# Per-graph processing of the final step: last feed-forward layernorm, residual and output layernorm moved to the vector engine, with stores per graph

A Trainium2 kernel in raw Bass, reviewed for correctness before it was run.

## The reference

~~~python
import numpy as np
import jax
import jax.numpy as jnp
def _softmax(x, axis=-1):
    return jax.nn.softmax(x, axis=axis)
def _gelu(x):
    return jax.nn.gelu(x, approximate=True)
def _silu(x):
    return jax.nn.silu(x)
def _sigmoid(x):
    return jax.nn.sigmoid(x)
def _layernorm(x, axis=-1, eps=1e-05):
    m = jnp.mean(x, axis=axis, keepdims=True)
    v = jnp.var(x, axis=axis, keepdims=True)
    return (x - m) / jnp.sqrt(v + eps)
def _scatter_add(tgt, idx, src, axis=0):
    return tgt.at[idx].add(src)
def _segment_sum(src, seg, n):
    return jax.ops.segment_sum(src, seg, n)
kernel_name = 'mk_adj_resnorm_d2_adj_r2_0e04cb'
def setup_inputs(seed: int=0):
    np.random.seed(seed)
    _w = jnp.asarray
    def _rec_inputs():
        import jax
        import jax.numpy as jnp
        _gk = jax.random.key(seed)
        x = -0.0002928 + 1 * jax.random.normal(jax.random.fold_in(_gk, 1), (64, 128, 256), jnp.float32)
        _w = (1.0 + jnp.arange(128, dtype=jnp.float32)) ** (-0.5)
        _w = _w / _w.mean()
        _pij = jnp.clip(0.0625 * _w[:, None] * _w[None, :], 0.0, 1.0)
        _a = jax.random.uniform(jax.random.fold_in(_gk, 2), (64, 128, 128)) < _pij
        _a = jnp.logical_or(_a, jnp.eye(128, dtype=bool))
        adj = _a.astype(jnp.int32)
        return (x, adj)
    x, adj = _rec_inputs()
    def _L0_gnn_setup():
        import jax, jax.numpy as jnp
        import numpy as np
        B, N, D = (8, 512, 256)
        NH = 8
        DK = D // NH
        key = jax.random.key(seed)
        ks = jax.random.split(key, 6)
        x = jax.random.normal(ks[0], (B, N, D), dtype=jnp.float32)
        adj = jax.random.randint(ks[1], (B, N, N), 0, 2, dtype=jnp.int32)
        adj = jnp.maximum(adj, jnp.eye(N, dtype=jnp.int32)[None])
        s = 1.0 / np.sqrt(D)
        Wq = jax.random.normal(ks[2], (D, D), dtype=jnp.float32) * s
        Wk = jax.random.normal(ks[3], (D, D), dtype=jnp.float32) * s
        Wv = jax.random.normal(ks[4], (D, D), dtype=jnp.float32) * s
        Wo = jax.random.normal(ks[5], (D, D), dtype=jnp.float32) * s
        return {'x': x, 'adj': adj, 'Wq': Wq, 'Wk': Wk, 'Wv': Wv, 'Wo': Wo}
    _L0_gnn_all = _L0_gnn_setup()
    _L0_gnn_in = {k: v for k, v in _L0_gnn_all.items() if k in ('Wq', 'Wk', 'Wv', 'Wo')}
    del _L0_gnn_all
    def _L1_gnn_setup():
        import jax, jax.numpy as jnp
        import numpy as np
        L = 3
        D = 256
        B, N = (8, 512)
        EPS = 1e-05
        def layernorm(x, gamma, beta):
            mu = jnp.mean(x, axis=-1, keepdims=True)
            var = jnp.var(x, axis=-1, keepdims=True)
            return (x - mu) * jax.lax.rsqrt(var + EPS) * gamma + beta
        key = jax.random.key(seed)
        ks = jax.random.split(key, 12)
        s = 1.0 / np.sqrt(D)
        node_features = jax.random.normal(ks[0], (B, N, D), dtype=jnp.float32)
        adjacency_matrix = jax.random.randint(ks[1], (B, N, N), 0, 2, dtype=jnp.int32)
        return {'node_features': node_features, 'adjacency_matrix': adjacency_matrix, 'attn_w': jax.random.normal(ks[2], (L, 2 * D), dtype=jnp.float32) * (1.0 / np.sqrt(2 * D)), 'attn_b': jax.random.normal(ks[3], (L,), dtype=jnp.float32) * 0.01, 'W1': jax.random.normal(ks[4], (L, D, 4 * D), dtype=jnp.float32) * s, 'b1': jnp.zeros((L, 4 * D), dtype=jnp.float32), 'W2': jax.random.normal(ks[5], (L, 4 * D, D), dtype=jnp.float32) * (1.0 / np.sqrt(4 * D)), 'b2': jnp.zeros((L, D), dtype=jnp.float32), 'g1': jnp.ones((L, D), dtype=jnp.float32), 'beta1': jnp.zeros((L, D), dtype=jnp.float32), 'g2': jnp.ones((L, D), dtype=jnp.float32), 'beta2': jnp.zeros((L, D), dtype=jnp.float32)}
    _L1_gnn_all = _L1_gnn_setup()
    _L1_gnn_in = {k: v for k, v in _L1_gnn_all.items() if k in ('attn_w', 'attn_b', 'W1', 'b1', 'W2', 'b2', 'g1', 'beta1', 'g2', 'beta2')}
    del _L1_gnn_all
    return {'x': x, 'adj': adj, 'L0_gnn_Wq': _L0_gnn_in['Wq'], 'L0_gnn_Wk': _L0_gnn_in['Wk'], 'L0_gnn_Wv': _L0_gnn_in['Wv'], 'L0_gnn_Wo': _L0_gnn_in['Wo'], 'L1_gnn_attn_w': _L1_gnn_in['attn_w'], 'L1_gnn_attn_b': _L1_gnn_in['attn_b'], 'L1_gnn_W1': _L1_gnn_in['W1'], 'L1_gnn_b1': _L1_gnn_in['b1'], 'L1_gnn_W2': _L1_gnn_in['W2'], 'L1_gnn_b2': _L1_gnn_in['b2'], 'L1_gnn_g1': _L1_gnn_in['g1'], 'L1_gnn_beta1': _L1_gnn_in['beta1'], 'L1_gnn_g2': _L1_gnn_in['g2'], 'L1_gnn_beta2': _L1_gnn_in['beta2']}
def reference(x, adj, L0_gnn_Wq, L0_gnn_Wk, L0_gnn_Wv, L0_gnn_Wo, L1_gnn_attn_w, L1_gnn_attn_b, L1_gnn_W1, L1_gnn_b1, L1_gnn_W2, L1_gnn_b2, L1_gnn_g1, L1_gnn_beta1, L1_gnn_g2, L1_gnn_beta2):
    import jax
    import jax.numpy as jnp
    def _L0_gnn_ref(x, adj, Wq, Wk, Wv, Wo):
        import jax, jax.numpy as jnp
        import numpy as np
        B, N, D = (8, 512, 256)
        NH = 8
        DK = D // NH
        b, n, d = x.shape
        sqrt_dk = jnp.asarray(np.sqrt(DK), dtype=x.dtype)
        def heads(t):
            return t.reshape(b, n, NH, DK).transpose(0, 2, 1, 3)
        q = heads(x @ Wq)
        k = heads(x @ Wk)
        v = heads(x @ Wv)
        scores = jnp.einsum('bhnd,bhmd->bhnm', q, k) / sqrt_dk
        mask = adj.astype(bool)[:, None]
        scores = jnp.where(mask, scores, -jnp.inf)
        attn = jax.nn.softmax(scores, axis=-1)
        out = jnp.einsum('bhnm,bhmd->bhnd', attn, v)
        out = out.transpose(0, 2, 1, 3).reshape(b, n, d)
        return jax.nn.relu(out) @ Wo
    def _L1_gnn_ref(node_features, adjacency_matrix, attn_w, attn_b, W1, b1, W2, b2, g1, beta1, g2, beta2):
        import jax, jax.numpy as jnp
        import numpy as np
        L = 3
        D = 256
        B, N = (8, 512)
        EPS = 1e-05
        def layernorm(x, gamma, beta):
            mu = jnp.mean(x, axis=-1, keepdims=True)
            var = jnp.var(x, axis=-1, keepdims=True)
            return (x - mu) * jax.lax.rsqrt(var + EPS) * gamma + beta
        n = adjacency_matrix.shape[-1]
        mask = adjacency_matrix.astype(jnp.float32) + jnp.eye(n, dtype=jnp.float32) > 0
        x = node_features
        d = x.shape[-1]
        for l in range(attn_w.shape[0]):
            si = x @ attn_w[l, :d]
            sj = x @ attn_w[l, d:]
            scores = si[:, :, None] + sj[:, None, :] + attn_b[l]
            scores = jnp.where(scores >= 0, scores, 0.2 * scores)
            scores = jnp.where(mask, scores, -jnp.inf)
            attn = jax.nn.softmax(scores, axis=-1)
            agg = jnp.einsum('bij,bjd->bid', attn, x)
            h = layernorm(x + agg, g1[l], beta1[l])
            ff = jax.nn.gelu(h @ W1[l] + b1[l], approximate=False) @ W2[l] + b2[l]
            x = layernorm(h + ff, g2[l], beta2[l])
        return x
    x = _layernorm(x + _L0_gnn_ref(x, adj, L0_gnn_Wq, L0_gnn_Wk, L0_gnn_Wv, L0_gnn_Wo), axis=-1)
    x = _layernorm(x + _L1_gnn_ref(x, adj, L1_gnn_attn_w, L1_gnn_attn_b, L1_gnn_W1, L1_gnn_b1, L1_gnn_W2, L1_gnn_b2, L1_gnn_g1, L1_gnn_beta1, L1_gnn_g2, L1_gnn_beta2), axis=-1)
    return x
_drawn_inputs = setup_inputs
def setup_inputs(seed=0):
    import zlib
    import numpy as np
    out = dict(_drawn_inputs(seed))
    spreads = {'L1_gnn_b1': (0.0, 0.1),
     'L1_gnn_b2': (0.0, 0.1),
     'L1_gnn_g1': (1.0, 0.2),
     'L1_gnn_beta1': (0.0, 0.1),
     'L1_gnn_g2': (1.0, 0.2),
     'L1_gnn_beta2': (0.0, 0.1)}
    factors = {'L1_gnn_attn_b': 64.0}
    for name, (base, spread) in spreads.items():
        noise = np.random.default_rng([zlib.crc32(name.encode()), seed]).standard_normal(out[name].shape)
        drawn = base * np.exp(spread * noise) if base else spread * noise
        out[name] = jnp.asarray(drawn.astype(out[name].dtype))
    for name, factor in factors.items():
        out[name] = (out[name] * factor).astype(out[name].dtype)
    return out
~~~

## The kernel before

This version passed the check below.

Parts that the change does not touch are left out, as marked.

~~~python
from contextlib import ExitStack
import concourse.bass as bass
from concourse import mybir
F32 = mybir.dt.float32
F32R = mybir.dt.float32r
I32 = mybir.dt.int32
ALU = mybir.AluOpType
ACT = mybir.ActivationFunctionType
P = 128
GROUP = 4
EPS = 1e-5
MASKED = -1e30
FFB = [0, 1, 2, 0, 1, 2, 0, 1]
START = 1
LOWEST = -3.0e38
def split_product(pe, out, w, x, w_of, x_of, ks=(0, 1)):
    terms = [(a, b, k) for k in ks for a, b in ((0, 0), (0, 1), (1, 0))]
    for n, (a, b, k) in enumerate(terms):
        last = pe.matmul(out, w_of(w[a], k), x_of(x[b], k), start=(n == 0 and k == 0),
                         stop=(n == len(terms) - 1 and k == 1))
    return last
def gnn_kernel(nc, x_in, xT_in, adj, Wq, Wk, Wv, Wo, attn_w, attn_b, W1, b1c, W2, b2, g1, g1c, beta1, beta1c, g2, beta2, out):
    B, N, D = x_in.shape
    L, _, F = W1.shape
    NH = 8
    DK = D // NH
    KT = D // P
    FT = F // P
    NG = B // GROUP
    TOK = GROUP * N
    T = L * NG
    SCALE = 1.0 / float(DK) ** 0.5
    assert N == P and KT == 2 and TOK == 512 and FT == 8 and NG % 2 == 0
    hist = nc.dram_tensor("hist", [T + NG, GROUP, N, D], F32).ap()
    mask_hist = nc.dram_tensor("mask_hist", [NG, GROUP, N, N], F32).ap()
# ... lines 36 to 38 left out
    def layer_of(t):
        l = t >> (NG.bit_length() - 1)
        return l if isinstance(l, int) else nc.s_assert_within(
            l, 0, L - 1, skip_runtime_bounds_check_because="t is a step, below L * NG")
    def block_of(dram, t):
        return dram[bass.ds(t, 1)].rearrange("o j p d -> p (o j) d")
    with ExitStack() as whole:
        def tensor_maker(ctx, stage=""):
            return lambda name, shape, dt=F32: ctx.enter_context(nc.sbuf_tensor(stage + name, shape, dt))
        def sem_maker(ctx):
            return lambda *names: [ctx.enter_context(nc.semaphore(n)) for n in names]
        sb, sems = tensor_maker(whole), sem_maker(whole)
        ps = whole.enter_context(nc.psum_tensor("ps", [P, 8, 512], F32))
# ... lines 52 to 65 left out
        XW = D + 2
# ... lines 67 to 80 left out
        def load_step(e, t, par, half):
            e.wait_ge(stored[par], START + 16 * (half + 1))
            e.dma_start(gx[par][:, :, 0:D], block_of(hist, t)).then_inc(g_ld[par], 16)
            l = layer_of(t)
            e.dma_start(aw[par][:].rearrange("p a d -> p (a d)"),
                        attn_w[bass.ds(l, 1), :].to_broadcast([P, 2 * D])).then_inc(g_ld[par], 16)
            e.dma_start(ab[par][:], attn_b[bass.ds(l, 1)].rearrange("(a o) -> a o", o=1).to_broadcast([P, 1])).then_inc(m_ld[par], 16)
            e.dma_start(gmask[par][:], block_of(mask_hist, t & (NG - 1))).then_inc(m_ld[par], 16)
        fence_dve = sb("fence_dve", [P, 192])
        holds = {"dve": 0, "pool": 0}
        fence_pool = sb("fence_pool", [P, 192])
        def hold_dve(e, sem, value):
            e.wait_ge(sem, value)
            n = holds["dve"] = holds["dve"] + 1
            e.memset(fence_dve[:, n:n + 1], 0.0)
        def hold_pool(e, sem, value):
            e.wait_ge(sem, value)
            n = holds["pool"] = holds["pool"] + 1
            e.tensor_tensor(fence_pool[:, n:n + 1], half_neg[:, 0:1], half_neg[:, 0:1], ALU.add)
        def layernorm_on_pool(e, chain, n0, stats, inv, y, dest, done=None):
            e.tensor_tensor(inv[:, 0, :], stats[:, :, 1], eps[:], ALU.add).then_inc(chain, 1)
            e.tensor_scalar(inv[:, 1, :], stats[:, :, 0], -1.0, None, ALU.mult).then_inc(chain, 1)
            e.wait_ge(chain, n0 + 1)
            e.tensor_tensor(inv[:, 2, :], inv[:, 0, :], half_neg[:], ALU.pow).then_inc(chain, 1)
            e.wait_ge(chain, n0 + 3)
            e.tensor_tensor(inv[:, 3, :], inv[:, 1, :], inv[:, 2, :], ALU.mult).then_inc(chain, 1)
            hold_pool(e, chain, n0 + 4)
            for j in range(GROUP):
                last = e.tensor_scalar(dest[:, j, :], y[:, j, 0:D], inv[:, 2, j:j + 1], inv[:, 3, j:j + 1],
                                       ALU.mult, ALU.add)
            last.then_inc(chain if done is None else done, 1)
        def ln_group(e, t, par):
            e.wait_ge(mv_out, t + 1)
            layernorm_on_pool(e, ln_chain, 4 * t, mv[par], inv, y[par], xo[par], ln_out)
            e.wait_ge(ln_out, START + t + 1)
        with ExitStack() as ctx:
# ... lines 117 to 150 left out
            S = ps[:, 0:4, 0:2 * N]
            WO = ps[:, 0, 0:D]
            A = [ps[:, 4, :], ps[:, 5, :]]
            PB = [ps[:, 6, :], ps[:, 7, :]]
# ... lines 155 to 169 left out
            def _(e):
                def load(t, par):
                    e.dma_start(xl[par][:], block_of(x_g, t)).then_inc(x_ld[par], 16)
                    e.dma_start(adjl[par][:], block_of(adj_g, t)).then_inc(x_ld[par], 16)
                def load_xT(t):
                    e.dma_start(xT_raw[:].rearrange("p k n -> p (k n)"),
# ... lines 176 to 180 left out
                def load_constants():
                    for n, c in ((0, g1), (1, beta1), (3, g2), (4, beta2)):
                        e.dma_start(affine[:, :, n, :], on_all(c)).then_inc(const_ld, 16)
                    e.dma_start(b2_rows[:], on_all(b2)).then_inc(const_ld, 16)
                    for cols, c in ((b1_cols, b1c), (g1_cols, g1c), (beta1_cols, beta1c)):
                        e.dma_start(cols[:].rearrange("p l m -> p (l m)"), c).then_inc(const_ld, 16)
                load_xT(0)
                for n, w in ((0, Wq), (1, Wk)):
                    e.dma_start(w_raw[:, n], w.rearrange("(k p) n -> p k n", p=P)).then_inc(wa_ld[0], 16)
                e.dma_start(adjl[0][:], block_of(adj_g, 0)).then_inc(x_ld[0], 16)
                e.dma_start(xl[0][:], block_of(x_g, 0)).then_inc(x_ld[0], 16)
                e.wait_ge(xT_lo_out, 1)
                load_xT(1)
# ... lines 194 to 198 left out
                load_constants()
                def body(q, par, more, xT_more=True):
                    t = 2 * q + par
                    e.wait_ge(masks_made, 2 * (t + 1))
                    e.dma_start(block_of(mask_hist, t), mask1[par][:]).then_inc(mask1_st[par], 16)
                    if xT_more:
                        e.wait_ge(xT_lo_out, t + 3)
# ... lines 206 to 209 left out
                    if not isinstance(t, int) or t < NG - 1:
                        e.wait_ge(ln_out, START + t + 1)
                        e.dma_start(block_of(hist, t), xo[par][:]).then_inc(stored[par], 16)
                with e.Fori(0, NG // 2 - 2) as q:
                    for par in range(2):
# ... lines 215 to 222 left out
                for par in range(2):
                    e.wait_ge(mask1_st[par], START + 16 * (NG // 2))
            @block.gpsimd
            def _(e):
# ... lines 227 to 230 left out
                e.memset(eps[:], EPS)
                e.memset(half_neg[:], -0.5).then_inc(eye_made, 1)
                e.sem_inc(ln_out, START)
                e.wait_ge(eye_made, 2)
# ... lines 235 to 253 left out
                PARTS = [(k, slice(n * TOK // 2, (n + 1) * TOK // 2)) for k in range(KT) for n in range(2)]
# ... lines 255 to 270 left out
                def body(q, par, a1, a2):
# ... lines 272 to 280 left out
                    if isinstance(t, int) and t == NG - 1:
                        e.wait_ge(const_ld, 16 * 8)
                        e.tensor_tensor(affine[:, :, 2, :], affine[:, :, 1, :], b2_rows[:], ALU.add).then_inc(aff_set, 1)
                        return
                    e.wait_ge(stored[par], START + 16 * q)
# ... lines 286 to 415 left out
            def _(e):
                e.sem_inc(y_out, START)
                e.sem_inc(att_out, START)
                def split_weights(n):
                    pair = slice(2 * n, 2 * n + 2)
                    e.wait_ge(wa_ld[n], 32)
                    if n == 0:
# ... lines 423 to 425 left out
                        e.scalar_tensor_tensor(out=w_lo[:, 0], in0=w_raw[:, 0], scalar=-SCALE, in1=w_hi[:, 0].bitcast(F32),
                                               op0=ALU.mult, op1=ALU.subtract)
                        e.tensor_tensor(w_lo[:, 1], w_raw[:, 1], w_hi[:, 1].bitcast(F32), ALU.subtract).then_inc(wa_split, 1)
                        return
                    e.tensor_copy(w_hi[:, pair], w_raw[:, pair]).then_inc(wa_split, 1)
                    e.wait_ge(wa_split, 2 * n + 1)
                    e.tensor_tensor(w_lo[:, pair], w_raw[:, pair], w_hi[:, pair].bitcast(F32), ALU.subtract).then_inc(wa_split, 1)
                def masked_scores(i, t_, par, j):
                    if j == 0:
# ... lines 435 to 442 left out
                def statistics(i, par, j):
                    e.wait_ge(y_out, START + i + 1)
                    e.bn_stats(stats[:, j, :], y[par][:, j, :]).then_inc(bn_out, 1)
                    if j == GROUP - 1:
                        hold_dve(e, bn_out, i + 1)
# ... lines 448 to 450 left out
                def residual(q, i, par, j, before):
# ... lines 452 to 455 left out
                    e.wait_ge(wo_made, i + 1)
                    e.tensor_tensor(y[par][:, j, :], WO, xl[par][:, j, :], ALU.add).then_inc(y_out, 1)
                def body(q, par, a1, a2, before=True):
                    t = 2 * q + par
                    for j, i, _, (has2, t2, par2, j2) in graphs(q, par, a1):
# ... lines 461 to 475 left out
                        e.scalar_tensor_tensor(out=att[:].rearrange("p k n -> p (k n)"), in0=PB[0][:, 0:D], scalar=0.0,
                                               in1=rdenT[:].rearrange("p k n -> p (k n)"), op0=ALU.max, op1=ALU.mult).then_inc(att_out, 1)
                        e.wait_ge(att_out, START + i + 1)
                        e.tensor_copy(attT[0][:], att[:]).then_inc(attT_hi_out, 1)
                        e.wait_ge(attT_hi_out, i + 1)
                        e.tensor_tensor(attT[1][:], att[:], attT[0][:].bitcast(F32), ALU.subtract).then_inc(attT_lo_out, 1)
                        if has2:
                            masked_scores(i + 2, t2, par2, j2)
# ... lines 484 to 492 left out
        with ExitStack() as ctx:
            sb = tensor_maker(ctx, "gnn_")
            W = [sb("w1_hi", [P, KT, F], F32R), sb("w1_lo", [P, KT, F], F32R)]
            V = [[sb(f"w2_hi{i}", [P, FT, D], F32R), sb(f"w2_lo{i}", [P, FT, D], F32R)] for i in range(2)]
# ... lines 497 to 507 left out
            y1 = sb("res1", [P, GROUP, D])
            y2 = sb("res2", [P, GROUP, D])
            norm = sb("norm", [P, GROUP, D])
            n1 = sb("n1", [P, GROUP, D])
            hb = [sb(f"hb{i}", [P, GROUP, D]) for i in range(2)]
            hT = [sb("hT_hi", [P, KT, TOK], F32R), sb("hT_lo", [P, KT, TOK], F32R)]
            g = [sb("g_hi", [P, FT, TOK], F32R), sb("g_lo", [P, FT, TOK], F32R)]
            st1 = sb("st1", [P, GROUP, 6])
            st2 = sb("st2", [P, GROUP, 6])
            mv1 = sb("mv1", [P, GROUP, 2])
            mv2 = sb("mv2", [P, GROUP, 2])
            fin = [sb(f"fin{i}", [P, GROUP, D]) for i in range(2)]
            st3 = sb("st3", [P, GROUP, 6])
            mv3 = sb("mv3", [P, GROUP, 2])
            inv3 = sb("inv3", [P, 2, GROUP])
            affine3 = [sb(f"affine3_{i}", [P, 2, GROUP]) for i in range(2)]
            fin_ld = sems("fin_ld_even", "fin_ld_odd")
            out_stored = sems("out_stored_even", "out_stored_odd")
            fin_sum, bn3_out, mv3_out, ln3, norm3_out, fin_out = sems(
                "fin_sum", "bn3_out", "mv3_out", "ln3", "norm3_out", "fin_out")
            (w1_hi_set, w1_split, w2_hi_set, w2_split, x_ones, ff1_made, gelu_out, g_lo_out, pT_made, pT_out, agg_made, aij_out, sjT_made,
             u_out, bias_step, bias_out, exp_out, p_out, recip_out, y1_out, bn1_out, mv1_out, ln1, n1_out, hb_out,
             hT_made, hT_hi_out, hT_lo_out, ff2_made, y2_out, bn2_out, mv2_out, ln2, norm2_out, x_out) = sems(
                *("g_" + n for n in (
                    "w1_hi_set", "w1_split", "w2_hi_set", "w2_split", "x_ones", "ff1_made", "gelu_out", "g_lo_out", "pT_made", "pT_out",
                    "agg_made", "aij_out", "sjT_made", "u_out", "bias_step", "bias_out", "exp_out", "p_out",
                    "recip_out", "y1_out", "bn1_out", "mv1_out", "ln1", "n1_out", "hb_out", "hT_made", "hT_hi_out",
                    "hT_lo_out", "ff2_made", "y2_out", "bn2_out", "mv2_out", "ln2", "norm2_out", "x_out")))
            FF1 = [ps[:, i, :] for i in range(3)]
            FF2 = [ps[:, 3, 0:D], ps[:, 4, 0:D]]
            AGG = [ps[:, 5, :], ps[:, 6, :]]
            TB = ps[:, 7, :]
            shift, z = [TB[:, GROUP * i:GROUP * (i + 1)] for i in range(2)]
            e2 = TB
            HT = [TB, AGG[0]]
            FIRST = (L - 1) * NG
            def steps(e, body, peel_layer_end=False, peel_last_layer=False):
                pairs = NG // 2
                for l in range(L - 1):
                    with e.Fori(l * pairs, (l + 1) * pairs - peel_layer_end) as q:
                        for par in range(2):
                            body(q, par, 3, l, 0, 0)
                    if peel_layer_end:
                        for par in range(2):
                            body((l + 1) * pairs - 1, par, 3, l, 1 + par, 0)
                first = (L - 1) * pairs
                if peel_last_layer:
                    for par in range(2):
                        body(first, par, 3, L - 1, 0, 1 + par)
                with e.Fori(first + peel_last_layer, L * pairs - 2) as q:
                    for par in range(2):
                        body(q, par, 3, L - 1, 0, 3 if peel_last_layer else 0)
                for t in range(T - 4, T):
                    body(t // 2, t % 2, T - 1 - t, L - 1, 0, 3)
            def ahead(q, par, d):
                return 2 * q + (par + d), (par + d) % 2, q + (par + d) // 2
            block = ctx.enter_context(nc.Block())
            @block.sync
            def _(e):
                def load_fin(t, par):
                    e.dma_start(fin[par][:], block_of(hist, t - FIRST)).then_inc(fin_ld[par], 16)
                def load_ahead(q, par):
                    _, _, h1 = ahead(q, par, 1)
                    t3, p3, h3 = ahead(q, par, 3)
                    e.wait_ge(y1_out, GROUP * (2 * q + par + 2))
                    load_step(e, t3, p3, h3)
                def store_x(q, par):
                    t = 2 * q + par
                    e.wait_ge(x_out, t + 1)
                    e.dma_start(block_of(hist, t + NG), xo[par][:]).then_inc(stored[par], 16)
                def store_out(q, par):
                    t = 2 * q + par
                    n = t - FIRST
                    half = q - FIRST // 2
                    e.wait_ge(fin_out, START + n + 1)
                    e.dma_start(block_of(out_g, n), fin[par][:]).then_inc(out_stored[par], 16)
                    if not isinstance(q, int) or t + 2 < T:
                        e.wait_ge(out_stored[par], 16 * (half + 1))
                        load_fin(t + 2, par)
                e.wait_ge(ln_out, START + NG)
                e.dma_start(block_of(hist, NG - 1), xo[1][:]).then_inc(stored[1], 16)
                for t in range(2):
                    e.dma_start(fin[t][:], block_of(hist, t)).then_inc(fin_ld[t], 16)
                e.wait_ge(y1_out, GROUP)
                load_step(e, 2, 0, 1)
                pairs = NG // 2
                def pair_of_steps(q):
                    load_ahead(q, 1)
                    store_x(q, 0)
                    load_ahead(q + 1, 0)
                    store_x(q, 1)
                load_ahead(0, 0)
                with e.Fori(0, L - 1) as l:
                    pair_of_steps(l * pairs)
                    e.wait_ge(w1_split, 2 * (l + 1))
                    load_w1(e, l + 1)
                    pair_of_steps(l * pairs + 1)
                    e.wait_ge(w2_split, l + 1)
                    load_w2(e, l + 1)
                    with e.Fori(2, pairs) as p:
                        pair_of_steps(l * pairs + p)
                first = (L - 1) * pairs
                load_ahead(first, 1)
                with e.Fori(first + 1, L * pairs - 2) as q:
                    for par in range(2):
                        load_ahead(q, par)
                        store_out(q - 1, par)
                load_ahead(L * pairs - 2, 0)
                for t in range(T - 6, T):
                    store_out(t // 2, t % 2)
                for par in range(2):
                    e.wait_ge(stored[par], START + 16 * T // 2)
                    e.wait_ge(out_stored[par], 16 * NG // 2)
            @block.gpsimd
            def _(e):
                for par in range(2):
                    e.memset(x[par][:, :, D:XW], 1.0).then_inc(x_ones, 1)
                e.wait_ge(stored[1], START + 16 * (NG // 2 - 1))
                ln_group(e, NG - 1, 1)
                e.sem_inc(norm2_out, START)
                e.sem_inc(fin_out, START)
                e.sem_inc(norm3_out, START)
                e.wait_ge(aff_set, 1)
                def row(l, n):
                    return affine[:, bass.ds(l, 1), n, :].rearrange("p o d -> p (o d)")
                def ln_attention(t1, par1):
                    l = layer_of(t1)
                    if not isinstance(t1, int):
                        e.wait_ge(hT_made, 2 * t1)
                    e.wait_ge(mv1_out, t1 + 1)
# ... lines 638 to 647 left out
                def ln_ffn(t, par, half, last_layer):
# ... lines 649 to 655 left out
                    e.wait_ge(ln2, 5 * t + 5)
                    e.wait_ge(stored[par], START + 16 * (T // 2 if last_layer else half + NG // 2))
                    for j in range(GROUP):
                        ins = e.tensor_tensor(xo[par][:, j, :], norm[:, j, :], row(l, 4), ALU.add)
                    ins.then_inc(x_out, 1)
                    e.wait_ge(x_out, t + 1)
                def first_w2_lo():
                    hi, lo = V[0]
                    e.wait_ge(w2_hi_set, 1)
                    for m in range(FT):
                        ins = e.tensor_tensor(lo[:, m, :], w2_raw[:, m, :], hi[:, m, :].bitcast(F32), ALU.subtract)
                    ins.then_inc(w2_split, 1)
                def final_sum(t, par, half):
                    e.wait_ge(fin_ld[par], 16 * (half - FIRST // 2 + 1))
                    for j in range(GROUP):
                        ins = e.tensor_tensor(fin[par][:, j, :], fin[par][:, j, :], xo[par][:, j, :], ALU.add)
                    ins.then_inc(fin_sum, 1)
                def final_factors(t1, par1, reused):
                    n = t1 - FIRST
                    e.wait_ge(mv3_out, n + 1)
                    e.tensor_tensor(inv3[:, 0, :], mv3[:, :, 1], eps[:], ALU.add).then_inc(ln3, 1)
                    if reused:
                        e.wait_ge(fin_out, START + n - 1)
                    e.wait_ge(ln3, 3 * n + 1)
                    e.tensor_tensor(affine3[par1][:, 0, :], inv3[:, 0, :], half_neg[:], ALU.pow).then_inc(ln3, 1)
                    e.tensor_scalar(inv3[:, 1, :], mv3[:, :, 0], -1.0, None, ALU.mult).then_inc(ln3, 1)
                    e.wait_ge(ln3, 3 * n + 3)
                    e.tensor_tensor(affine3[par1][:, 1, :], inv3[:, 1, :], affine3[par1][:, 0, :], ALU.mult).then_inc(norm3_out, 1)
                def body(q, par, more, layer, last_pair, final):
                    if more >= 1:
                        t1, p1, _ = ahead(q, par, 1)
                        ln_attention(t1, p1)
                    if final >= 2:
                        t1, p1, _ = ahead(q, par, -1)
                        final_factors(t1, p1, final == 3)
                    ln_ffn(2 * q + par, par, q, final >= 1)
                    if final >= 1:
                        final_sum(2 * q + par, par, q)
                first_w2_lo()
                ln_attention(0, 0)
                steps(e, body, peel_layer_end=True, peel_last_layer=True)
                final_factors(T - 1, 1, True)
            @block.tensor
            def _(e):
                def probs_T(t1):
                    e.wait_ge(p_out, t1 + 1)
                    for j in range(GROUP):
                        mm = e.transpose(TB[:, j * N:(j + 1) * N], e1[:, j, :], ident[:])
                    mm.then_inc(pT_made, 1)
                def aggregate(t1, par1, j):
                    if j == 0:
                        e.wait_ge(pT_out, t1 + 1)
                    if j >= 2:
                        e.wait_ge(y1_out, GROUP * t1 + j - 1)
                    e.matmul(AGG[j % 2][:, 0:XW], pT[:, j, :], x[par1][:, j, :], start=True, stop=True).then_inc(agg_made, 1)
                def spread_sj(t2):
# ... lines 712 to 716 left out
                def transpose_h(t1):
                    e.wait_ge(n1_out, t1 + 1)
                    for k in range(KT):
                        for j in range(GROUP):
                            mm = e.transpose(HT[k][:, j * N:(j + 1) * N], n1[:, j, k * P:(k + 1) * P], ident[:])
                        mm.then_inc(hT_made, 1)
                def ffn2(t, j, more, layer):
                    W2 = V[layer % 2]
                    e.wait_ge(y2_out, START + GROUP * t + (j - 1 if j >= 2 else 0))
# ... lines 726 to 735 left out
                    mm.then_inc(ff2_made, 1)
                def body(q, par, more, layer, last_pair, final):
                    t = 2 * q + par
                    t1, p1, _ = ahead(q, par, 1)
# ... lines 740 to 773 left out
            def _(e):
# ... lines 775 to 785 left out
                def hT_hi(t1):
                    l = layer_of(t1)
                    for k in range(KT):
# ... lines 789 to 791 left out
                        e.activation(HT[k], HT[k], ACT.Identity, bias=shift, scale=gain).then_inc(hT_hi_out, 1)
                def final_norm(t0, par):
                    e.wait_ge(norm3_out, START + t0 - FIRST + 1)
                    for j in range(GROUP):
                        ins = e.activation(fin[par][:, j, :], fin[par][:, j, :], ACT.Identity,
# ... lines 797 to 802 left out
                def split_w2_hi(l):
                    e.wait_ge(w_ld, 32 * (l + 1))
                    e.copy(V[l % 2][0][:], w2_raw[:]).then_inc(w2_hi_set, 1)
                def body(q, par, more, layer, last_pair, final):
                    t = 2 * q + par
                    l = layer_of(t)
# ... lines 809 to 812 left out
                    for m in range(FT):
# ... lines 814 to 816 left out
                        e.activation(FF1[FFB[m]], FF1[FFB[m]], ACT.Gelu, bias=bias).then_inc(gelu_out, 1)
                    if more >= 2:
                        exps(t + 2)
                    if final == 3:
                        final_norm(t - 2, par)
                    if last_pair == 1:
                        split_w2_hi(layer + 1)
                    if last_pair == 2:
                        split_w1_hi(layer + 1)
                    if more >= 1:
                        hT_hi(t + 1)
                        if par == 0:
                            gelu_table(1)
                split_w1_hi(0)
                split_w2_hi(0)
                exps(0)
                copy_pT(0)
                exps(1)
                hT_hi(0)
                steps(e, body, peel_layer_end=True, peel_last_layer=True)
                final_norm(T - 2, 0)
                final_norm(T - 1, 1)
            @block.vector
            def _(e):
                def attention_sums(t2, par2, half2, j):
                    if j == 0:
                        e.wait_ge(g_ld[par2], 32 * (half2 + 1))
                        if not isinstance(t2, int) or t2:
                            e.wait_ge(sjT_made, t2)
                    for n, s in ((0, s_i), (1, s_j)):
                        ins = e.tensor_tensor_reduce(out=junk[:, j, n, :], in0=x[par2][:, j, 0:D], in1=aw[par2][:, n, :],
                                                     scale=1.0, scalar=0.0, op0=ALU.mult, op1=ALU.add,
                                                     accum_out=s[:, j:j + 1])
                    if j == GROUP - 1:
                        ins.then_inc(aij_out, 1)
                def masked_sums(t2, par2, half2):
                    e.wait_ge(m_ld[par2], 32 * (half2 + 1))
                    hold_dve(e, sjT_made, t2 + 1)
                    for j in range(GROUP):
                        ins = e.tensor_tensor_reduce(out=u[:, j, :], in0=TB[:, j * N:(j + 1) * N], in1=mask[par2][:, j, :],
                                                     scale=1.0, scalar=LOWEST, op0=ALU.add, op1=ALU.max,
                                                     accum_out=top[:, j:j + 1])
                    ins.then_inc(u_out, 1)
                def attention_shifts(t2, par2):
                    e.wait_ge(aij_out, t2 + 1)
                    e.wait_ge(u_out, t2 + 1)
                    e.tensor_scalar(shift, s_i[:], ab[par2][:, 0:1], None, ALU.add).then_inc(bias_step, 1)
                    e.wait_ge(bias_step, 3 * t2 + 1)
                    e.tensor_tensor(z, shift, top[:], ALU.add)
                    e.tensor_tensor(small[:, 0, :], shift, top[:], ALU.add).then_inc(bias_step, 1)
                    e.wait_ge(bias_step, 3 * t2 + 2)
                    e.scalar_tensor_tensor(out=small[:, 1, :], in0=z, scalar=0.2, in1=small[:, 0, :],
                                           op0=ALU.mult, op1=ALU.max).then_inc(bias_step, 1)
                    e.wait_ge(bias_step, 3 * t2 + 3)
                    e.tensor_tensor(small[:, 2, :], shift, small[:, 1, :], ALU.subtract)
                    e.scalar_tensor_tensor(out=small[:, 3, :], in0=shift, scalar=0.2, in1=small[:, 1, :],
                                           op0=ALU.mult, op1=ALU.subtract).then_inc(bias_out, 1)
                def probs_max(t1):
                    e.wait_ge(exp_out, t1 + 1)
                    e.tensor_tensor(e1[:].rearrange("p j n -> p (j n)"), e2, e1[:].rearrange("p j n -> p (j n)"),
                                    ALU.max).then_inc(p_out, 1)
                def residual1(t1, par1, j):
# ... lines 879 to 883 left out
                    e.scalar_tensor_tensor(out=y1[:, j, :], in0=bank[:, 0:D], scalar=rden[:, j:j + 1],
                                           in1=x[par1][:, j, 0:D], op0=ALU.mult, op1=ALU.add).then_inc(y1_out, 1)
                def stats1(t1, j):
                    e.wait_ge(y1_out, GROUP * t1 + j + 1)
                    e.bn_stats(st1[:, j, :], y1[:, j, :]).then_inc(bn1_out, 1)
                def mean_variance1(t1):
                    hold_dve(e, bn1_out, GROUP * (t1 + 1))
                    for j in range(GROUP):
                        ins = e.bn_aggr(mv1[:, j, :], st1[:, j, :])
                    ins.then_inc(mv1_out, 1)
                def residual2(t, par, j):
                    n = GROUP * t + j
                    if j == 0:
                        e.wait_ge(hb_out, t + 1)
                        e.wait_ge(norm2_out, START + t)
                    e.wait_ge(ff2_made, n + 1)
                    e.tensor_tensor(y2[:, j, :], FF2[j % 2], hb[par][:, j, :], ALU.add).then_inc(y2_out, 1)
                def stats2(t, j):
                    e.wait_ge(y2_out, START + GROUP * t + j + 1)
                    e.bn_stats(st2[:, j, :], y2[:, j, :]).then_inc(bn2_out, 1)
                def gelu_lo(t, m):
                    e.wait_ge(gelu_out, 8 * t + m + 1)
                    e.tensor_tensor(g[1][:, m, :], FF1[FFB[m]], g[0][:, m, :].bitcast(F32), ALU.subtract).then_inc(g_lo_out, 1)
                def hT_lo(t1):
                    for k in range(KT):
                        e.wait_ge(hT_hi_out, 2 * t1 + k + 1)
                        e.tensor_tensor(hT[1][:, k, :], HT[k], hT[0][:, k, :].bitcast(F32), ALU.subtract).then_inc(hT_lo_out, 1)
                def final_statistics(q, par):
                    t1, p1, _ = ahead(q, par, -1)
                    n = t1 - FIRST
                    e.wait_ge(fin_sum, n + 1)
                    for j in range(GROUP):
                        ins = e.bn_stats(st3[:, j, :], fin[p1][:, j, :])
                    ins.then_inc(bn3_out, 1)
                    e.wait_ge(norm3_out, START + n)
                    hold_dve(e, bn3_out, n + 1)
                    for j in range(GROUP):
                        ins = e.bn_aggr(mv3[:, j, :], st3[:, j, :])
                    ins.then_inc(mv3_out, 1)
                def split_w2_lo(l):
                    hi, lo = V[l % 2]
                    e.wait_ge(w2_hi_set, l + 1)
                    for m in range(0, FT, 2):
                        ins = e.tensor_tensor(lo[:, m:m + 2, :], w2_raw[:, m:m + 2, :], hi[:, m:m + 2, :].bitcast(F32),
                                              ALU.subtract)
                    ins.then_inc(w2_split, 1)
                def split_w1_lo(l, k):
                    e.wait_ge(w1_hi_set, KT * l + k + 1)
                    e.tensor_tensor(W[1][:, k, :], w1_raw[:, k, :], W[0][:, k, :].bitcast(F32), ALU.subtract).then_inc(w1_split, 1)
                def body(q, par, more, layer, last_pair, final):
                    t = 2 * q + par
                    t1, p1, _ = ahead(q, par, 1)
                    t2, p2, h2 = ahead(q, par, 2)
                    t3, p3, h3 = ahead(q, par, 3)
                    for m in range(FT):
                        gelu_lo(t, m)
                        if more >= 1 and m == 0:
                            e.wait_ge(n1_out, t1)
                        if more >= 1 and m < GROUP:
                            residual1(t1, p1, m)
                        if more >= 1 and 1 <= m <= GROUP:
                            stats1(t1, m - 1)
                        if more >= 1 and m == GROUP:
                            mean_variance1(t1)
                        if more >= 2 and m == 5:
                            masked_sums(t2, p2, h2)
                        if more >= 2 and m == 6:
                            attention_shifts(t2, p2)
                    residual2(t, par, 0)
                    if final >= 2:
                        final_statistics(q, par)
                    if more >= 3 and final < 2:
                        attention_sums(t3, p3, h3, 0)
                        attention_sums(t3, p3, h3, 1)
                    if more >= 2:
                        probs_max(t2)
                    residual2(t, par, 1)
                    if more >= 3 and final >= 2:
                        attention_sums(t3, p3, h3, 0)
                        attention_sums(t3, p3, h3, 1)
                    if last_pair == 1:
                        split_w2_lo(layer + 1)
                    if last_pair == 2:
                        split_w1_lo(layer + 1, 0)
                        split_w1_lo(layer + 1, 1)
                    residual2(t, par, 2)
                    if more >= 1:
                        hT_lo(t1)
                    if more >= 3:
# ... lines 973 to 988 left out
                split_w1_lo(0, 0)
                split_w1_lo(0, 1)
                for j in range(GROUP):
                    residual1(0, 0, j)
                    stats1(0, j)
                mean_variance1(0)
                for j in range(GROUP):
                    attention_sums(1, 1, 0, j)
                masked_sums(1, 1, 0)
                attention_shifts(1, 1)
                probs_max(1)
                hT_lo(0)
                for j in range(GROUP):
                    attention_sums(2, 0, 1, j)
                steps(e, body, peel_layer_end=True, peel_last_layer=True)
                final_statistics(T // 2, 0)
def kernel(**inputs):
    import numpy as np
    import concourse.bacc as bacc
    from concourse.bass_utils import run_bass_kernel_spmd
    nc = bacc.Bacc("TRN2", target_bir_lowering=False, num_devices=1)
    names = ["x", "adj", "L0_gnn_Wq", "L0_gnn_Wk", "L0_gnn_Wv", "L0_gnn_Wo", "L1_gnn_attn_w", "L1_gnn_attn_b",
             "L1_gnn_W1", "L1_gnn_b1", "L1_gnn_W2", "L1_gnn_b2", "L1_gnn_g1", "L1_gnn_beta1", "L1_gnn_g2",
             "L1_gnn_beta2"]
    arrays, args = {}, []
    def columns(c):
        c = np.asarray(c)
        return c.reshape(c.shape[0], -1, P).transpose(2, 0, 1).reshape(P, -1)
    x = np.asarray(inputs["x"])
    B, N, D = x.shape
    laid = dict(inputs)
# ... lines 1020 to 1027 left out
    for name in names:
        a = np.ascontiguousarray(laid[name])
        arrays[f"in_{name}"] = a
        args.append(nc.dram_tensor(f"in_{name}", a.shape, mybir.dt.from_np(a.dtype), kind="ExternalInput").ap())
    out = nc.dram_tensor("out", arrays["in_x"].shape, F32, kind="ExternalOutput").ap()
# ... lines 1033 to 1036 left out
~~~

## The change

The change shortens the tail of the kernel. In the last step (t = T-1) the second layernorm, the outer residual and the closing layernorm run one graph at a time, chiefly on the vector engine. GpSimd supplies only the two reciprocal square roots, through `last_rstd`. The residual block is loaded early into the idle `x[T % 2]` and has beta added there. Each graph's result is built in `xo[(T - 1) % 2]` and stored as soon as it is ready, so computing one graph overlaps storing another.

~~~diff
--- before.py
+++ after.py
@@ -520,9 +520,13 @@
             st3 = sb("st3", [P, GROUP, 6])
             mv3 = sb("mv3", [P, GROUP, 2])
             inv3 = sb("inv3", [P, 2, GROUP])
             affine3 = [sb(f"affine3_{i}", [P, 2, GROUP]) for i in range(2)]
+            inv_last = sb("inv_last", [P, 4, GROUP])
             fin_ld = sems("fin_ld_even", "fin_ld_odd")
+            skip_ld, skip_set, mv2_last, var_set, rstd2_last, u_last, sum_last, mv3_last, rstd3_last, out_last = sems(
+                "skip_ld", "skip_set", "mv2_last", "var_set", "rstd2_last", "u_last", "sum_last", "mv3_last",
+                "rstd3_last", "out_last")
             out_stored = sems("out_stored_even", "out_stored_odd")
             fin_sum, bn3_out, mv3_out, ln3, norm3_out, fin_out = sems(
                 "fin_sum", "bn3_out", "mv3_out", "ln3", "norm3_out", "fin_out")
             (w1_hi_set, w1_split, w2_hi_set, w2_split, x_ones, ff1_made, gelu_out, g_lo_out, pT_made, pT_out, agg_made, aij_out, sjT_made,
@@ -540,8 +544,9 @@
             shift, z = [TB[:, GROUP * i:GROUP * (i + 1)] for i in range(2)]
             e2 = TB
             HT = [TB, AGG[0]]
             FIRST = (L - 1) * NG
+            skip, last_out = x[T % 2], xo[(T - 1) % 2]
             def steps(e, body, peel_layer_end=False, peel_last_layer=False):
                 pairs = NG // 2
                 for l in range(L - 1):
                     with e.Fori(l * pairs, (l + 1) * pairs - peel_layer_end) as q:
@@ -580,9 +585,9 @@
                     n = t - FIRST
                     half = q - FIRST // 2
                     e.wait_ge(fin_out, START + n + 1)
                     e.dma_start(block_of(out_g, n), fin[par][:]).then_inc(out_stored[par], 16)
-                    if not isinstance(q, int) or t + 2 < T:
+                    if not isinstance(q, int) or t + 2 < T - 1:
                         e.wait_ge(out_stored[par], 16 * (half + 1))
                         load_fin(t + 2, par)
                 e.wait_ge(ln_out, START + NG)
                 e.dma_start(block_of(hist, NG - 1), xo[1][:]).then_inc(stored[1], 16)
@@ -612,13 +617,20 @@
                     for par in range(2):
                         load_ahead(q, par)
                         store_out(q - 1, par)
                 load_ahead(L * pairs - 2, 0)
-                for t in range(T - 6, T):
+                for t in range(T - 6, T - 1):
                     store_out(t // 2, t % 2)
+                    if t == T - 5:
+                        e.wait_ge(y1_out, GROUP * (T - 1))
+                        e.dma_start(skip[:, :, 0:D], block_of(hist, NG - 1)).then_inc(skip_ld, 16)
+                for j in range(GROUP):
+                    e.wait_ge(out_last, j + 1)
+                    e.dma_start(block_of(out_g, NG - 1)[:, j, :], last_out[:, j, :]).then_inc(out_stored[1], 16)
                 for par in range(2):
                     e.wait_ge(stored[par], START + 16 * T // 2)
-                    e.wait_ge(out_stored[par], 16 * NG // 2)
+                e.wait_ge(out_stored[0], 16 * NG // 2)
+                e.wait_ge(out_stored[1], 16 * (NG // 2 - 1 + GROUP))
             @block.gpsimd
             def _(e):
                 for par in range(2):
                     e.memset(x[par][:, :, D:XW], 1.0).then_inc(x_ones, 1)
@@ -680,15 +692,28 @@
                     e.tensor_tensor(affine3[par1][:, 0, :], inv3[:, 0, :], half_neg[:], ALU.pow).then_inc(ln3, 1)
                     e.tensor_scalar(inv3[:, 1, :], mv3[:, :, 0], -1.0, None, ALU.mult).then_inc(ln3, 1)
                     e.wait_ge(ln3, 3 * n + 3)
                     e.tensor_tensor(affine3[par1][:, 1, :], inv3[:, 1, :], affine3[par1][:, 0, :], ALU.mult).then_inc(norm3_out, 1)
+                def last_rstd(mv, made, n, j, done):
+                    e.wait_ge(made, j + 1)
+                    e.tensor_tensor(inv_last[:, n, j:j + 1], mv[:, j, 1:2], eps[:, 0:1], ALU.add).then_inc(var_set, 1)
+                    e.wait_ge(var_set, 2 * j + n // 2 + 1)
+                    e.tensor_tensor(inv_last[:, n + 1, j:j + 1], inv_last[:, n, j:j + 1], half_neg[:, 0:1], ALU.pow).then_inc(done, 1)
                 def body(q, par, more, layer, last_pair, final):
                     if more >= 1:
                         t1, p1, _ = ahead(q, par, 1)
                         ln_attention(t1, p1)
                     if final >= 2:
                         t1, p1, _ = ahead(q, par, -1)
+                        if more == 0:
+                            last_rstd(mv2, mv2_last, 0, 0, rstd2_last)
                         final_factors(t1, p1, final == 3)
+                    if more == 0:
+                        for j in range(GROUP):
+                            if j:
+                                last_rstd(mv2, mv2_last, 0, j, rstd2_last)
+                            last_rstd(mv3, mv3_last, 2, j, rstd3_last)
+                        return
                     ln_ffn(2 * q + par, par, q, final >= 1)
                     if final >= 1:
                         final_sum(2 * q + par, par, q)
                 first_w2_lo()
@@ -834,9 +859,8 @@
                 exps(1)
                 hT_hi(0)
                 steps(e, body, peel_layer_end=True, peel_last_layer=True)
                 final_norm(T - 2, 0)
-                final_norm(T - 1, 1)
             @block.vector
             def _(e):
                 def attention_sums(t2, par2, half2, j):
                     if j == 0:
@@ -919,8 +943,47 @@
                     hold_dve(e, bn3_out, n + 1)
                     for j in range(GROUP):
                         ins = e.bn_aggr(mv3[:, j, :], st3[:, j, :])
                     ins.then_inc(mv3_out, 1)
+                def last_skip():
+                    e.wait_ge(skip_ld, 16)
+                    for j in range(GROUP):
+                        ins = e.tensor_tensor(skip[:, j, 0:D], skip[:, j, 0:D], affine[:, L - 1, 4, :], ALU.add)
+                    ins.then_inc(skip_set, 1)
+                def last_scaled(t, par, j):
+                    residual2(t, par, j)
+                    stats2(t, j)
+                    hold_dve(e, bn2_out, GROUP * t + j + 1)
+                    e.bn_aggr(mv2[:, j, :], st2[:, j, :]).then_inc(mv2_last, 1)
+                    e.wait_ge(mv2_last, j + 1)
+                    e.scalar_tensor_tensor(out=norm[:, j, :], in0=y2[:, j, :], scalar=mv2[:, j, 0:1],
+                                           in1=affine[:, L - 1, 3, :], op0=ALU.subtract, op1=ALU.mult).then_inc(u_last, 1)
+                def last_sum(j):
+                    if j == 0:
+                        e.wait_ge(skip_set, 1)
+                    e.wait_ge(u_last, j + 1)
+                    e.wait_ge(rstd2_last, j + 1)
+                    e.scalar_tensor_tensor(out=last_out[:, j, :], in0=norm[:, j, :], scalar=inv_last[:, 1, j:j + 1],
+                                           in1=skip[:, j, 0:D], op0=ALU.mult, op1=ALU.add).then_inc(sum_last, 1)
+                    e.wait_ge(sum_last, j + 1)
+                    e.bn_stats(st3[:, j, :], last_out[:, j, :]).then_inc(bn3_out, 1)
+                    hold_dve(e, bn3_out, NG - 1 + j + 1)
+                    e.bn_aggr(mv3[:, j, :], st3[:, j, :]).then_inc(mv3_last, 1)
+                def last_norm(j):
+                    e.wait_ge(mv3_last, j + 1)
+                    e.wait_ge(rstd3_last, j + 1)
+                    e.tensor_scalar(last_out[:, j, :], last_out[:, j, :], mv3[:, j, 0:1], inv_last[:, 3, j:j + 1],
+                                    ALU.subtract, ALU.mult).then_inc(out_last, 1)
+                def last_outputs(t, q, par):
+                    last_scaled(t, par, 0)
+                    final_statistics(q, par)
+                    e.wait_ge(norm3_out, START + NG - 1)
+                    last_sum(0)
+                    for j in range(1, GROUP):
+                        last_scaled(t, par, j)
+                        last_norm(j - 1)
+                        last_sum(j)
+                    last_norm(GROUP - 1)
                 def split_w2_lo(l):
                     hi, lo = V[l % 2]
                     e.wait_ge(w2_hi_set, l + 1)
                     for m in range(0, FT, 2):
@@ -934,8 +997,10 @@
                     t = 2 * q + par
                     t1, p1, _ = ahead(q, par, 1)
                     t2, p2, h2 = ahead(q, par, 2)
                     t3, p3, h3 = ahead(q, par, 3)
+                    if more == 0:
+                        last_skip()
                     for m in range(FT):
                         gelu_lo(t, m)
                         if more >= 1 and m == 0:
                             e.wait_ge(n1_out, t1)
@@ -948,8 +1013,11 @@
                         if more >= 2 and m == 5:
                             masked_sums(t2, p2, h2)
                         if more >= 2 and m == 6:
                             attention_shifts(t2, p2)
+                    if more == 0:
+                        last_outputs(t, q, par)
+                        return
                     residual2(t, par, 0)
                     if final >= 2:
                         final_statistics(q, par)
                     if more >= 3 and final < 2:
@@ -1000,9 +1068,8 @@
                 hT_lo(0)
                 for j in range(GROUP):
                     attention_sums(2, 0, 1, j)
                 steps(e, body, peel_layer_end=True, peel_last_layer=True)
-                final_statistics(T // 2, 0)
 def kernel(**inputs):
     import numpy as np
     import concourse.bacc as bacc
     from concourse.bass_utils import run_bass_kernel_spmd
~~~

## The check

The check is the build for the chip, then a run in the instruction-level simulator with its race detector on. The run must end, and the outputs must be finite and agree with the reference within bounds. The ways it can end:

A. it passes
B. a data race: two accesses to the same memory (SBUF, PSUM or DRAM) that nothing orders, a PSUM bank conflict among them
C. a semaphore race: a wait that different increments can meet, or an increment or clear that is not ordered with a wait and can change what the wait sees
D. deadlock or hang: instructions wait on each other for ever, whether the build finds the cycle, the simulator stops, or the run times out
E. NaN or inf turns up in an output or on the way
F. wrong values: finite, but they differ from the reference by more than the check allows
G. a read of memory that was never written or still holds another tile's data, or an access out of bounds
H. the build refuses the kernel: no space, an operand or instruction that the hardware rules do not allow, or a check of the builder such as low-precision accumulation
I. the chip stops the program with an error

## The review, before the run

Constants: NG = 16, T = 48, FIRST = 32. Only t = 47 has `more == 0`.

**`norm`, the place of least trust.** Until now GpSimd alone wrote and read `norm`. Now `last_scaled(47, par, 0)` writes `norm[:, 0, :]` on the vector engine.
- GpSimd's `ln_ffn(46)` still reads that slice in `e.tensor_tensor(xo[par][:, j, :], norm[:, j, :], row(l, 4), ALU.add)`. It signals this with `x_out`, then `fin_sum`.
- Before its write, the vector engine waits in `residual2` for `hb_out` ≥ 48, `norm2_out` ≥ START+47 and `ff2_made`. It then waits only on its own `y2_out`, `bn2_out` and `mv2_last`.
- `hb_out` 48 belongs to `ln_attention(47)`, which GpSimd runs before `ln_ffn(46)`.
- By the `ln2` count (four in `layernorm_on_pool`, a fifth for gamma), `norm2_out` marks the normalised values, before the gamma product and the beta add. It frees `y2`, not `norm`.
- The first wait that covers the beta add is `fin_sum` ≥ 15 in `final_statistics`, which comes after `last_scaled(t, par, 0)`.
- Indirect paths do not help. `skip_ld` follows `fin_out` of step 43 and `y1_out` 188, and the GELU and PE chain starts from `ln_attention(47)`.
- The Trainium skill (The Big Picture) says engines run independently unless a semaphore joins them. This is an unordered write against a read. Graphs 1 to 3 come after `final_statistics` and are safe.

**`mv3_out`, a second fault.** The diff drops `final_statistics(T // 2, 0)` and `final_norm(T - 1, 1)`, but GpSimd's closing `final_factors(T - 1, 1, True)` is in no hunk.
- It waits for `mv3_out` ≥ 16.
- `final_statistics` runs at t = 33, at 34..43, at 44..46 and inside `last_outputs`: 1+10+3+1 = 15 increments.
- `last_sum` signals `mv3_last` instead, so GpSimd would wait for ever at its tail. The racing write comes earlier in the run.

**Checked and safe**
- `skip = x[0]`: the load waits `y1_out` ≥ 4·47 = 188, so step 46 has finished `aggregate` and `residual1`. `skip_ld` then `skip_set` order the in-place add and its reader.
- `hist[15]`: sync has already waited on its store in `load_step`.
- `last_out = xo[1]`: its last GpSimd reader is `final_sum(45)`, covered by `fin_sum` ≥ 15. Each store waits `out_last` ≥ j+1.
- `st3`, `mv3`: `e.wait_ge(norm3_out, START + NG - 1)` follows `final_factors(46)`.
- `y2`, `mv2`: the old readers finish before `norm2_out` START+47.
- `var_set`: increments come in order and the waits 2j+1 and 2j+2 match. `bn3_out` is 15 before `last_sum`, and its waits are 16+j.
- `fin` loads: the `T - 1` bound gives eight even and seven odd blocks, and `final_sum` is skipped for 47.
- `out_stored`: even 8·16 = 128; odd (7+4)·16 = 176, the total waited for.
- Order inside the tail: `rstd2_last` for graph 0 precedes `final_factors(46)`, which needs `final_statistics` for 46. No cycle there.
- `affine`: GpSimd waited for the constants, and the vector engine inherits that through `hb_out`.
- Space: `inv_last` costs 64 bytes per partition. The ten extra semaphores look affordable.
- Numerics: (y2−mean)·g2·rstd + (skip+beta2), then a plain layernorm with eps, agrees with the reference.
- PSUM: the FF2 bank handshake through `y2_out` is unchanged.

The race arises before the hang. D comes first only if the detector reports after the run.

A 2%, B 53%, C 2%, D 38%, E 1%, F 1%, G 1%, H 2%, I 0%.

Forecast: B

## The result

The version failed with a data race.

~~~text
RaceCondition: Single-core race (core 0)
WRITE(gnn_norm) without proper synchronization with prior op READ(gnn_norm) which is Pool instruction #2350, but this WRITE is only synchronized with Pool instructions through #2345.
Prior Instruction I-4778 :  PL TensorTensor wait:S[stored_even]>=385 out=[dt.float32@xo0_set:[[1024, 128], [1, 256]]] in=[dt.float32@gnn_norm_set:[[1024, 128], [1, 256]], dt.float32@affine_set+3584:[[3840, 128], [1, 256]]] op=AluOpType.add 
Current Instruction I-10340 : DVE TensorScalarPtr wait:S[mv2_last]>=1 out=[dt.float32@gnn_norm_set:[[1024, 128], [1, 256]]] in=[dt.float32@gnn_res2_set:[[1024, 128], [1, 256]], dt.float32@gnn_mv2_set:[[8, 128], [1, 1]], dt.float32@affine_set+3328:[[3840, 128], [1, 256]]] op0=AluOpType.subtract reverse0=False op1=AluOpType.mult reverse1=False apply_transpose=False is_tensor_scalar_addr=False is_scalar_tensor_tensor=True is_tensor_tensor_scan=False negate_second_output=False  update:S[u_last]++1
~~~

## The repair

A later version passed the same check. Against the failing version:

~~~diff
--- before.py
+++ after.py
@@ -713,19 +713,18 @@
                                 last_rstd(mv2, mv2_last, 0, j, rstd2_last)
                             last_rstd(mv3, mv3_last, 2, j, rstd3_last)
                         return
                     ln_ffn(2 * q + par, par, q, final >= 1)
                     if final >= 1:
                         final_sum(2 * q + par, par, q)
                 first_w2_lo()
                 ln_attention(0, 0)
                 steps(e, body, peel_layer_end=True, peel_last_layer=True)
-                final_factors(T - 1, 1, True)
             @block.tensor
             def _(e):
                 def probs_T(t1):
                     e.wait_ge(p_out, t1 + 1)
                     for j in range(GROUP):
                         mm = e.transpose(TB[:, j * N:(j + 1) * N], e1[:, j, :], ident[:])
                     mm.then_inc(pT_made, 1)
                 def aggregate(t1, par1, j):
                     if j == 0:
@@ -949,26 +948,26 @@
                     for j in range(GROUP):
                         ins = e.tensor_tensor(skip[:, j, 0:D], skip[:, j, 0:D], affine[:, L - 1, 4, :], ALU.add)
                     ins.then_inc(skip_set, 1)
                 def last_scaled(t, par, j):
                     residual2(t, par, j)
                     stats2(t, j)
                     hold_dve(e, bn2_out, GROUP * t + j + 1)
                     e.bn_aggr(mv2[:, j, :], st2[:, j, :]).then_inc(mv2_last, 1)
                     e.wait_ge(mv2_last, j + 1)
-                    e.scalar_tensor_tensor(out=norm[:, j, :], in0=y2[:, j, :], scalar=mv2[:, j, 0:1],
+                    e.scalar_tensor_tensor(out=y1[:, j, :], in0=y2[:, j, :], scalar=mv2[:, j, 0:1],
                                            in1=affine[:, L - 1, 3, :], op0=ALU.subtract, op1=ALU.mult).then_inc(u_last, 1)
                 def last_sum(j):
                     if j == 0:
                         e.wait_ge(skip_set, 1)
                     e.wait_ge(u_last, j + 1)
                     e.wait_ge(rstd2_last, j + 1)
-                    e.scalar_tensor_tensor(out=last_out[:, j, :], in0=norm[:, j, :], scalar=inv_last[:, 1, j:j + 1],
+                    e.scalar_tensor_tensor(out=last_out[:, j, :], in0=y1[:, j, :], scalar=inv_last[:, 1, j:j + 1],
                                            in1=skip[:, j, 0:D], op0=ALU.mult, op1=ALU.add).then_inc(sum_last, 1)
                     e.wait_ge(sum_last, j + 1)
                     e.bn_stats(st3[:, j, :], last_out[:, j, :]).then_inc(bn3_out, 1)
                     hold_dve(e, bn3_out, NG - 1 + j + 1)
                     e.bn_aggr(mv3[:, j, :], st3[:, j, :]).then_inc(mv3_last, 1)
                 def last_norm(j):
                     e.wait_ge(mv3_last, j + 1)
                     e.wait_ge(rstd3_last, j + 1)
                     e.tensor_scalar(last_out[:, j, :], last_out[:, j, :], mv3[:, j, 0:1], inv_last[:, 3, j:j + 1],
~~~

## Which parts matter

Each of these was run through the same check:

- only the part of the repair at lines 722 to 722 (from `final_factors(T - 1, 1, True)`) of the failing version: failed with a data race, as before
- only the part of the repair at lines 958 to 958 (from `e.scalar_tensor_tensor(out=norm[:, j, :], in0=y2[:, j, :], scalar=mv2[`) of the failing version: deadlocked ("DeadlockException: Deadlock detected! / simulate(): machine quiescent with 6 timeline(s) still parked — deadlock: /   core 0 I-10432: parked on SemWait { wait: SyncWait { sync_type: semaphore, id: 97, ant_name: Some("barrier_Pool_Activation_PE_DVE_SP_release"), wait_mode: sem_ge_imm, wait_value: Some(1), wait_reg: None }, receive_overhead_ns: 4 }")
- only the part of the repair at lines 965 to 965 (from `e.scalar_tensor_tensor(out=last_out[:, j, :], in0=norm[:, j, :], scala`) of the failing version: failed with a data race, as before
- the repair without its part at lines 722 to 722 (from `final_factors(T - 1, 1, True)`) of the failing version: deadlocked ("DeadlockException: Deadlock detected! / simulate(): machine quiescent with 6 timeline(s) still parked — deadlock: /   core 0 I-10432: parked on SemWait { wait: SyncWait { sync_type: semaphore, id: 97, ant_name: Some("barrier_Pool_Activation_PE_DVE_SP_release"), wait_mode: sem_ge_imm, wait_value: Some(1), wait_reg: None }, receive_overhead_ns: 4 }")
- the repair without its part at lines 958 to 958 (from `e.scalar_tensor_tensor(out=norm[:, j, :], in0=y2[:, j, :], scalar=mv2[`) of the failing version: failed with a data race, as before
- the repair without its part at lines 965 to 965 (from `e.scalar_tensor_tensor(out=last_out[:, j, :], in0=norm[:, j, :], scala`) of the failing version: gave wrong values ("output 0 (64, 128, 256): relative error 1.325e-01 (under 2e-2 is asked for); farthest at (62, 1, 95): 0.8286529779434204 for 5.999710559844971")

## Why

**The fault.** `last_scaled` writes `norm` on the vector engine: `e.scalar_tensor_tensor(out=norm[:, j, :], in0=y2[:, j, :], scalar=mv2[:, j, 0:1],`. Before the change the printed code uses `norm` on GpSimd alone, which orders its own accesses with waits such as `e.wait_ge(ln2, 5 * t + 5)`. The new writer needs a wait that covers GpSimd's last read, and graph 0 has none.

**The message.**
- The prior read has output `xo0_set`, input `gnn_norm_set` at offset 0 and input `affine_set+3584`. The affine row holds 3·5·256 = 3840 elements, and 2·1280 + 4·256 = 3584, which is layer 2, row 4.
- Its wait, `stored_even` ≥ 385, is START + 16·24. This is the j = 0 trip of `ins = e.tensor_tensor(xo[par][:, j, :], norm[:, j, :], row(l, 4), ALU.add)` in an even step of the last layer.
- The current write has input `affine_set+3328` = 2·1280 + 3·256, row 3 of layer 2, and waits `mv2_last` ≥ 1. That is `last_scaled(t, par, 0)` in step 47.
- The even step must be 46. `residual2(47, par, 0)` waits `hb_out` ≥ 48, raised by `ln_attention(47)`, which GpSimd runs after every earlier `ln_ffn`.

**What was missing.** `residual2` also waits `norm2_out` ≥ START+47. The message says the write is synchronised through Pool instruction #2345, and the read is #2350. This fits `norm2_out` on the last normalising instruction, four gamma products after it, then the first add. Part of `ln_ffn` is left out, so that count is an inference. The first wait that covers the add is `e.wait_ge(fin_sum, n + 1)` in `final_statistics`, and `last_outputs` calls it after `last_scaled(t, par, 0)`. Graphs 1 to 3 are written after that wait.

**What removes the race.** Line 958 sends the product to `y1`. This is a cure: the conflicting access is gone. The vector engine itself writes `y1` in `residual1` and reads it in `stats1`. GpSimd's use of it as layernorm input would lie in left-out lines, ahead of the `hb_out` that `residual2` waits for; that is an inference, which the passing check supports. With line 958 alone the race disappears and the run deadlocks. Without it the race stays.

**Line 965** must follow, since `last_sum` would otherwise read `norm` as step 46 left it. The repair without that line gave relative error 1.325e-01, farthest at graph 62, inside the last block (60 to 63). It has no part in the race.

**Line 722** is a second, independent fault. In code order, the vector engine's increments of `mv3_out` come from `final_statistics` at steps 33, 34 to 43, 44 to 46 and once in `last_outputs`: 1 + 10 + 3 + 1 = 15. After its loops GpSimd runs `final_factors(T - 1, 1, True)`, which waits for 47 − 32 + 1 = 16. The change removed the call that supplied the sixteenth, and `last_sum` raises `mv3_last` instead. GpSimd waits for an increment that no remaining instruction makes. The tool names only an instruction parked at the barrier release. The repair without line 722 deadlocked and the full repair passed, which puts the hang on that call.

**Not settled.** The race report shows missing order, not a wrong byte. Putting a `fin_sum` wait ahead of `last_scaled(t, par, 0)` would also order the write; that is not run.

## On a chip

If the vector engine's write landed before GpSimd's add of step 46, graph 0 of that step (graph 56) would get a wrong output; the Trainium skill (The Big Picture) calls unsynchronised access by independent engines a real hazard. How likely that order is on a chip is not shown. By the code's count, the wait for the sixteenth `mv3_out` would also hang a chip.

## The review in hindsight

The review was right in letter and cause. The deciding step was asking what each semaphore covers: "`norm2_out` marks the normalised values, before the gamma product and the beta add. It frees `y2`, not `norm`." It also named the add that still reads `norm`, found the first covering wait in `final_statistics`, and saw that only graph 0 comes before it. The tool's message names exactly that pair.

It also found the second fault from a line in no hunk, by counting 15 increments of `mv3_out` against a wait for 16; the part runs bear this out. It ordered the two correctly, since the race precedes the hang in the run. No real flaw shows in the argument.

## What to carry to other kernels

When a change moves work to another engine, list every buffer the new code writes and find the wait that covers the last read and the last write by the old engine; a semaphore raised midway through a chain frees only the buffers finished with by then. Reusing a scratch buffer whose last accesses are already ordered can avoid a new wait, but every reader must move with the writer. When a call that increments a semaphore is deleted, count again the waits on it on all engines, including those in lines the change leaves alone.
